# A change to a kernel

A Trainium2 kernel in raw Bass. Each change is traced through the code before it is run; then its result is given, and at the end why.

## The inputs

From the reference program:

~~~python
kernel_name = 'mk_xattn_ffn_d1_seqx_r4_cf50e4'
~~~

The reference program's inputs, by name, type and shape:

~~~text
x: float32 [2, 1024, 256]
ctx_1024: float32 [2, 77, 256]
mask_1xSxS2_ff0: float32 [1, 1024, 77]
L0_xattn_kernel_q: float32 [256, 256]
L0_xattn_bias_q: float32 [256]
L0_xattn_kernel_k: float32 [256, 256]
L0_xattn_bias_k: float32 [256]
L0_xattn_kernel_v: float32 [256, 256]
L0_xattn_bias_v: float32 [256]
L0_ffn_gate_w: float32 [256, 32]
L0_ffn_shared_gate_w: float32 [256, 512]
L0_ffn_shared_up_w: float32 [256, 512]
L0_ffn_shared_down_w: float32 [512, 256]
L0_ffn_routed_gate_w: float32 [32, 256, 512]
L0_ffn_routed_up_w: float32 [32, 256, 512]
L0_ffn_routed_down_w: float32 [32, 512, 256]
~~~

## The kernel

This version passes the check below. Parts that the changes do not touch are left out, as marked.

~~~python
from contextlib import ExitStack
import concourse.bass as bass
from concourse import mybir
ALU = mybir.AluOpType
ACT = mybir.ActivationFunctionType
AX = mybir.AxisListType
F32 = mybir.dt.float32
BF16 = mybir.dt.bfloat16
I32 = mybir.dt.int32
U32 = mybir.dt.uint32
P = 128
def build_cross_attention_moe(nc, x, ctx_in, mask, wq, bq, wk, bk, wv, bv, gate_w,
                              sh_gate_w, sh_up_w, sh_down_w, ex_gate_w, ex_up_w, ex_down_w, out):
    B, S, D = x.shape
    KV = ctx_in.shape[1]
    NE = gate_w.shape[1]
    FF = sh_gate_w.shape[1]
    T = B * S
    NT = T // P
    NTB = S // P
    NU = NT // 2
    KD = D // P
    KF = FF // P
    GT = 512
    NG = T // GT
    HALVES = 2
    LW = P // HALVES
    MAX_CHUNKS = NE + (T - NE) // LW
    MAX_PAIRS = (MAX_CHUNKS + 1) // 2
    FH, DH = FF // HALVES, D // HALVES
    RING = 8
    SORTED_RING = 4
    EPS = 1e-5
    SCALE = float(D) ** -0.5
    LOG_LW = LW.bit_length() - 1
# ... lines 36 to 39 left out
    sorted_rows = nc.dram_tensor("sorted_rows", [T, D], F32, kind="Internal").ap()
    sorted_t = sorted_rows.rearrange("(i p) d -> p i d", p=P)
    slot_rows = nc.dram_tensor("slot_rows", [2 * MAX_PAIRS * LW, D], F32, kind="Internal").ap()
    slot_c = slot_rows.rearrange("(c t) (a d) -> c a t d", t=LW, a=HALVES)
    with ExitStack() as st:
        def sb(name, shape, dt=F32):
            return st.enter_context(nc.sbuf_tensor(name, shape, dt))
        def sem(name):
            return st.enter_context(nc.semaphore(name))
        bank = [st.enter_context(nc.psum_tensor(f"bank{i}", [P, 512], F32)) for i in range(8)]
        ident = sb("ident", [P, P])
        before = sb("before", [P, P], BF16)
# ... lines 52 to 60 left out
        def carve(parts, *shape):
            n = 1
            for s_ in shape:
                n *= s_
            a = taken[0]
            taken[0] += n
            assert taken[0] <= 2 * KF * GT
            view = h_place[0:parts, a:a + n]
            if len(shape) == 2:
                view = view.rearrange("p (a b) -> p a b", a=shape[0])
            return view
        h_s = h_place[:].rearrange("p (g m t) -> p g m t", g=2, m=KF)
# ... lines 73 to 88 left out
        x1 = sb("x1", [P, NT, D])
        xs_flat = sb("xs_flat", [P, KD * (T + LW)])
        xn = xs_flat[:, 0:NT * D].rearrange("p (i d) -> p i d", i=NT)
# ... lines 92 to 109 left out
        xnT = sb("xnT", [P, KD, T])
# ... lines 111 to 113 left out
        half_tanh = sb("half_tanh", [P, NT])
        score = sb("score", [P, NT])
# ... lines 116 to 135 left out
        shg = sb("shg", [P, KD, FF])
        shu = sb("shu", [P, KD, FF])
        shd = sb("shd", [P, KF, D])
# ... lines 139 to 153 left out
        shared_in = sem("shared_in")
# ... lines 155 to 179 left out
        x1_ready = sem("x1_ready")
        ln2_stats = sem("ln2_stats")
        rstd2_ready = sem("rstd2_ready")
        xn2_ready = sem("xn2_ready")
        tE = sem("tE")
        xnT_ready = sem("xnT_ready")
        gate_ready = sem("gate_ready")
        top_ready = sem("top_ready")
        tanh_ready = sem("tanh_ready")
        xs_ready = sem("xs_ready")
        onehot_ready = sem("onehot_ready")
        ranks_ready = sem("ranks_ready")
        pos_ready = sem("pos_ready")
        slot_ready = sem("slot_ready")
        begin_done = sem("begin_done")
        tX = sem("tX")
        xsT_ready = sem("xsT_ready")
        table_ready = sem("table_ready")
        sh_gu = sem("sh_gu")
        sh_silu = sem("sh_silu")
        sh_h = sem("sh_h")
        sh_down = sem("sh_down")
        residual_ready = sem("residual_ready")
        x_ready = sem("x_ready")
        g_done = sem("g_done")
        u_done = sem("u_done")
        silu_done = sem("silu_done")
        h_ready = sem("h_ready")
        hT_done = sem("hT_done")
        hT_ready = sem("hT_ready")
        down_done = sem("down_done")
        y_ready = sem("y_ready")
        sum_ready = sem("sum_ready")
        pool_waited = sem("pool_waited")
        PARTS = "p (t n) -> p t n"
        FLAT = "p a b -> p (a b)"
        FREE1, FREE2, FREE_H = 1, 2, 4
        def pair_count(eng):
            return eng.value_load(pair_n[0:1, 0:1], min_val=NE // 2, max_val=MAX_PAIRS)
        block = st.enter_context(nc.Block())
        @block.sync
        def _(sp):
            def load_expert(e, s):
                sp.dma_start(ring_gu[:, s, 0], ex_gate_w[bass.ds(e, 1)].rearrange("a (k p) f -> p (a k) f", p=P)).then_inc(gu_in[s], 16)
                sp.dma_start(ring_gu[:, s, 1], ex_up_w[bass.ds(e, 1)].rearrange("a (k p) f -> p (a k) f", p=P)).then_inc(gu_in[s], 16)
                sp.dma_start(ring_d[:, s], ex_down_w[bass.ds(e, 1)].rearrange("a (m p) d -> p (a m) d", p=P)).then_inc(d_in[s], 16)
            sp.dma_start(x1[:, 0:4], x_t[:, 0:4]).then_inc(x_in[0], 16)
            sp.dma_start(ctx_sb, ctx_in.rearrange("b k d -> k b d")).then_inc(ctx_w_in, 16)
            for dst, src in ((wk_sb, wk), (wq_sb, wq), (wv_sb, wv)):
                sp.dma_start(dst, src.rearrange("(k p) d -> p k d", p=P)).then_inc(ctx_w_in, 16)
            for dst, src in ((bq_row, bq), (bk_row, bk), (bv_row, bv)):
                sp.dma_start(dst[:], src.rearrange("(a d) -> a d", a=1)).then_inc(ctx_w_in, 16)
            sp.dma_start(mask_sb, mask[0].rearrange("(i p) k -> p i k", p=P)).then_inc(mask_in, 16)
            for g in range(1, 4):
                sp.dma_start(x1[:, 4 * g:4 * g + 4], x_t[:, 4 * g:4 * g + 4]).then_inc(x_in[g], 16)
            sp.dma_start(gate_sb[:], gate_w.rearrange("(k p) e -> p k e", p=P)).then_inc(gate_in, 16)
            sp.dma_start(shg[:], sh_gate_w.rearrange("(k p) f -> p k f", p=P)).then_inc(shared_in, 16)
            sp.dma_start(shu[:], sh_up_w.rearrange("(k p) f -> p k f", p=P)).then_inc(shared_in, 16)
            sp.dma_start(shd[:], sh_down_w.rearrange("(m p) d -> p m d", p=P)).then_inc(shared_in, 16)
            for s in range(RING):
                load_expert(s, s)
            sp.wait_ge(scattered, 16 * NT)
            sp.wait_ge(slot_ready, 2)
            for u in range(NU):
                b = u % SORTED_RING
                if u >= SORTED_RING:
                    sp.wait_ge(tX, u - SORTED_RING + 1)
                sp.dma_start(sorted_pair[b], sorted_t[:, 2 * u:2 * u + 2]).then_inc(sorted_in[b], 16)
            sp.wait_ge(table_ready, 2)
            with sp.Fori(0, NE // RING - 1) as it:
                for s in range(RING):
                    e = RING * it + s
                    end = sp.value_load(chunk_end[0:1, bass.ds(e, 1)], min_val=1, max_val=MAX_CHUNKS)
                    sp.wait_ge(down_done, HALVES * end)
                    load_expert(e + RING, s)
            for u in range(NU):
                sp.wait_ge(sum_ready, u + 1)
                sp.dma_start(out_t[:, 2 * u:2 * u + 2], x1[:, 2 * u:2 * u + 2]).then_inc(out_done, 16)
            sp.wait_ge(out_done, 16 * NU)
        @block.gpsimd
        def _(pool):
            steps = [0]
            def step(ins):
                steps[0] += 1
                ins.then_inc(pool_step, 1)
                pool.wait_ge(pool_step, steps[0])
            g_ = nc.gpsimd
            step(g_.memset(ident[:], 0.0))
            g_.affine_select(out=ident[:], in_=ident[:], compare_op=ALU.not_equal, fill=1.0, base=0,
                             pattern=[[-1, P]], channel_multiplier=1).then_inc(consts, 1)
            g_.memset(ones_row[:], 1.0).then_inc(consts, 1)
            g_.memset(power[:], -0.5).then_inc(consts, 1)
            step(g_.memset(zeros[:], 0.0))
            g_.dma_start(slot_rows[NE * LW:].rearrange("(p r) d -> p r d", p=P),
                         zeros[:].to_broadcast([P, (2 * MAX_PAIRS - NE) * LW // P, D])).then_inc(zeros_out, 16)
            pool.wait_ge(consts, 3)
            for g in range(4):
                a = 4 * g
                pool.wait_ge(ln1_stats, 4 * g + 4)
                step(g_.tensor_scalar(var1[:, a:a + 4], mv1[:, a:a + 4, 1], EPS, None, ALU.add))
                step(g_.tensor_tensor(rstd1[:, a:a + 4], var1[:, a:a + 4], power[:, 0:4], ALU.pow))
                step(g_.tensor_tensor(shift1[:, a:a + 4], mv1[:, a:a + 4, 0], rstd1[:, a:a + 4], ALU.mult))
                g_.tensor_scalar(shift1[:, a:a + 4], shift1[:, a:a + 4], -1.0, None, ALU.mult).then_inc(rstd1_ready, 1)
            g_.memset(ones_bf[:], 1.0).then_inc(consts, 1)
            step(g_.memset(before[:], 0.0))
            g_.affine_select(out=before[:], in_=before[:], compare_op=ALU.is_ge, fill=1.0, base=0,
                             pattern=[[-1, P]], channel_multiplier=1).then_inc(consts, 1)
            g_.iota(iota_row[:], pattern=[[1, P]], base=0, channel_multiplier=0,
                    allow_small_or_imprecise_dtypes=True).then_inc(consts, 1)
            g_.iota(iota_p[:], pattern=[[0, 1]], base=0, channel_multiplier=1,
                    allow_small_or_imprecise_dtypes=True).then_inc(consts, 1)
            g_.memset(ones_scan[:], 1.0).then_inc(consts, 1)
            def rstd_2(u):
                a = 2 * u
                pool.wait_ge(ln2_stats, 2 * u + 2)
                step(g_.tensor_scalar(var2[:, a:a + 2], mv2[:, a:a + 2, 1], EPS, None, ALU.add))
                g_.tensor_tensor(rstd2[:, a:a + 2], var2[:, a:a + 2], power[:, 0:2], ALU.pow).then_inc(rstd2_ready, 1)
            def scaled(u):
                a = 2 * u
                pool.wait_ge(tanh_ready, u + 1)
                step(g_.tensor_scalar(score[:, a:a + 2], half_tanh[:, a:a + 2], 0.5, 0.5, ALU.mult, ALU.add))
                pool.wait_ge(tE, u + 1)
                for i in (a, a + 1):
                    g_.tensor_scalar(xn[:, i], xn[:, i], score[:, i:i + 1], None, ALU.mult).then_inc(xs_ready, 1)
            for t in range(4, NU + 7):
                if 0 <= t - 7 < NU:
                    scaled(t - 7)
                if 0 <= t - 4 < NU:
                    rstd_2(t - 4)
            pool.wait_ge(xs_ready, NT)
            pool.wait_ge(pos_ready, 1)
            for i in range(NT):
                g_.indirect_dma_start(
                    out=sorted_rows, out_offset=bass.IndirectOffsetOnAxis(ap=pos[:, i:i + 1], axis=0),
                    in_=xn[:, i, :], in_offset=None).then_inc(scattered, 16)
            pool.wait_ge(scattered, 16 * NT)
            g_.memset(xsT[:, :, T:T + LW], 0.0).then_inc(xsT_ready, 1)
            pool.wait_ge(table_ready, 2)
            pairs = pair_count(pool)
            for q in (0, 1):
                pool.wait_ge(y_stored[q], 16 * pairs)
            pool.sem_inc(pool_waited, 1)
            for i in range(NT):
                g_.indirect_dma_start(
                    out=y_t[:, i, :], out_offset=None, in_=slot_rows,
                    in_offset=bass.IndirectOffsetOnAxis(ap=slot_i[:, i:i + 1], axis=0)).then_inc(y_in[i // 2], 16)
        @block.vector
        def _(dve):
            v = nc.vector
            steps = [0]
            def step(ins):
                steps[0] += 1
                ins.then_inc(dve_step, 1)
                dve.wait_ge(dve_step, steps[0])
            def layer_stats(u, stats, mv, done):
                a = 2 * u
                steps[0] += 1
                v.bn_stats(stats[:, a], x1[:, a]).then_inc(dve_step, 1)
                step(v.bn_stats(stats[:, a + 1], x1[:, a + 1]))
                for i in (a, a + 1):
                    v.bn_aggr(mv[:, i], stats[:, i]).then_inc(done, 1)
            def stage_mask(u):
                a = 2 * u
                dve.wait_ge(logits_ready, u + 1)
                c = 2 * (u % 3)
                if u >= 3:
                    dve.wait_ge(tP, u - 2)
                step(v.tensor_tensor(probs[:, c:c + 2], bank[1][:, 0:2 * KV].rearrange(PARTS, t=2),
                                     mask_b[:, a // NTB, a % NTB:a % NTB + 2], ALU.add))
                v.tensor_reduce(nmax[:, a:a + 2], probs[:, c:c + 2], AX.X, ALU.max, negate=True).then_inc(s_ready, 1)
            def stage_x1(u):
                a = 2 * u
                dve.wait_ge(p_ready, 2 * u + 2)
                step(v.reciprocal(rsum[:, a:a + 2], psum_p[:, a:a + 2]))
                dve.wait_ge(av_ready, u + 1)
                dve.wait_ge(xn_ready, 2 * u + 2)
                for j in (0, 1):
                    v.scalar_tensor_tensor(out=x1[:, a + j], in0=bank[3][:, j * D:(j + 1) * D],
                                           scalar=rsum[:, a + j:a + j + 1], in1=x1[:, a + j],
                                           op0=ALU.mult, op1=ALU.add).then_inc(x1_ready, 1)
                dve.wait_ge(x1_ready, 2 * u + 2)
                layer_stats(u, stats2, mv2, ln2_stats)
            def stage_xn2(u):
                a = 2 * u
                dve.wait_ge(rstd2_ready, u + 1)
                dve.wait_ge(tA, u + 1)
                for i in (a, a + 1):
                    v.tensor_scalar(xn[:, i], x1[:, i], mv2[:, i, 0:1], rstd2[:, i:i + 1],
                                    ALU.subtract, ALU.mult).then_inc(xn2_ready, 1)
            def stage_top(u):
                a = 2 * u
                dve.wait_ge(gate_ready, u + 1)
                for j in (0, 1):
                    g = bank[5][:, j * NE:(j + 1) * NE]
                    step(v.max(top8[:, a + j], g))
                    v.max_index(idx8[:, a + j], top8[:, a + j], g).then_inc(top_ready, 1)
            for u in (0, 1):
                dve.wait_ge(x_in[0], 16)
                layer_stats(u, stats1, mv1, ln1_stats)
            dve.wait_ge(prep_pe, 1)
            v.tensor_copy(ctxT.rearrange("p k n -> p (k n)"), bank[6][:, 0:KD * B * KV]).then_inc(prep_dve, 1)
            dve.wait_ge(prep_pe, 4)
            v.tensor_copy(kT.rearrange("p k n -> p (k n)"), bank[5][:, 0:KD * B * KV]).then_inc(prep_dve, 1)
            for u in range(2, 4):
                dve.wait_ge(x_in[u // 2], 16)
                layer_stats(u, stats1, mv1, ln1_stats)
            dve.wait_ge(prep_pe, 6)
            step(v.tensor_scalar(bias_k[:], bank[1][:, 0:B * KV], SCALE, None, ALU.mult))
            dve.wait_ge(mask_in, 16)
            for b in range(B):
                v.tensor_tensor(mask_b[:, b], mask_sb,
                                bias_k[:, b * KV:(b + 1) * KV].rearrange("p (a k) -> p a k", a=1).to_broadcast([P, NTB, KV]),
                                ALU.add).then_inc(prep_dve, 1)
            for u in range(4, NU):
                dve.wait_ge(x_in[u // 2], 16)
                layer_stats(u, stats1, mv1, ln1_stats)
            dve.wait_ge(prep_dve, 4)
            for t in range(2, NU + 6):
                if 0 <= t - 5 < NU:
                    stage_xn2(t - 5)
                if 0 <= t - 4 < NU:
                    stage_x1(t - 4)
                if 0 <= t - 6 < NU:
                    stage_top(t - 6)
                if 0 <= t - 2 < NU:
                    stage_mask(t - 2)
            dve.wait_ge(top_ready, NT)
            dve.wait_ge(consts, 8)
            step(v.tensor_copy(expert_f[:], idx8[:, :, 0]))
            v.tensor_tensor(onehot[:], iota_row[:, 0:NE].rearrange("p (a e) -> p a e", a=1).to_broadcast([P, NT, NE]),
                            expert_f[:].rearrange("p (i a) -> p i a", a=1).to_broadcast([P, NT, NE]),
                            ALU.is_equal).then_inc(onehot_ready, 1)
            dve.wait_ge(onehot_ready, 1)
            dve.wait_ge(ranks_ready, 1)
            step(v.tensor_copy(tot, bank[7][:].rearrange("p (i e) -> p e i", e=NE)))
            step(v.tensor_tensor_scan(first.rearrange(FLAT), ones_scan[:], tot.rearrange(FLAT), 0.0,
                                      ALU.mult, ALU.add))
            step(v.tensor_tensor(first, first, tot, ALU.subtract))
            step(v.tensor_tensor(place, bank[6][:].rearrange("p (i e) -> p i e", e=NE),
                                 first.rearrange("p e i -> p i e"), ALU.add))
            step(v.tensor_tensor(place, place, onehot[:], ALU.mult))
            step(v.tensor_reduce(pos_f[:], place, AX.X, ALU.add))
            v.tensor_copy(pos[:], pos_f[:]).then_inc(pos_ready, 1)
# ... lines 423 to 427 left out
            steps[0] += 1
            v.tensor_tensor_scan(chunk_cum[:], ones_scan[:, 0:NE], chunk_f[:], 0.0, ALU.mult, ALU.add).then_inc(dve_step, 1)
            step(v.scalar_tensor_tensor(out=padding[:], in0=chunk_f[:], scalar=float(LW), in1=count_f[:],
                                        op0=ALU.mult, op1=ALU.subtract))
# ... lines 432 to 437 left out
            v.tensor_copy(slot_i[:], slot_f[:]).then_inc(slot_ready, 1)
            step(v.tensor_scalar(done_before[:], chunk_cum[:], iota_p[:], None, ALU.is_le))
            step(v.tensor_tensor(done_before[:], done_before[:], padding[:], ALU.mult))
            step(v.tensor_reduce(begin_f[:], done_before[:], AX.X, ALU.add))
            v.scalar_tensor_tensor(out=begin_f[:], in0=iota_p[:], scalar=float(LW), in1=begin_f[:],
                                   op0=ALU.mult, op1=ALU.subtract).then_inc(slot_ready, 1)
            step(v.tensor_scalar(pair_f[:, 0:1], chunk_cum[0:1, NE - 1:NE], 1.0, None, ALU.add))
            step(v.tensor_copy(pair_n[:, 0:1], pair_f[:, 0:1]))
            step(v.tensor_scalar(pair_n[:, 0:1], pair_n[:, 0:1], 1, None, ALU.arith_shift_right))
            step(v.tensor_copy(pair_f[:, 0:1], pair_n[:, 0:1]))
            step(v.scalar_tensor_tensor(out=pair_f[:, 1:2], in0=pair_f[:, 0:1], scalar=2.0, in1=chunk_cum[0:1, NE - 1:NE],
                                        op0=ALU.mult, op1=ALU.subtract))
            step(v.tensor_copy(pair_n[:, 1:2], pair_f[:, 1:2]))
            v.tensor_copy(chunk_end[:], chunk_cum[0:1]).then_inc(table_ready, 1)
            v.tensor_tensor(chunk_first[:], chunk_cum[0:1], chunk_f[0:1], ALU.subtract).then_inc(table_ready, 1)
            with dve.Fori(0, NG // 2) as it:
                def shared_h(g2, m):
                    n = KF * g2 + m
                    dve.wait_ge(sh_silu, 2 * KF * it + n + 1)
                    v.tensor_tensor(h_s[:, g2, m], h_s[:, g2, m], bank[2 + n % 2][:], ALU.mult).then_inc(sh_h, 1)
                def shared_residual(w):
                    dve.wait_ge(sh_down, 4 * it + w + 1 + FREE_H)
                    rows = x1[:, bass.ds(2 * (4 * it + w), 2)]
                    v.tensor_tensor(rows, bank[4 + w % 2][:].rearrange(PARTS, t=2), rows, ALU.add).then_inc(residual_ready, 1)
                for m in range(KF):
                    shared_h(0, m)
                shared_h(1, 0)
                shared_h(1, 1)
                shared_residual(0)
                shared_residual(1)
                shared_h(1, 2)
                shared_h(1, 3)
                shared_residual(2)
                shared_residual(3)
            dve.wait_ge(begin_done, 1)
            step(v.tensor_scalar(begin[:], bank[0][0:1, 0:P], float(T), None, ALU.min))
            def take_x(c):
                col = dve.value_load(begin[0:1, bass.ds(c, 1)], min_val=0, max_val=T)
                dve.wait_ge(u_done, HALVES * c)
                v.tensor_copy(x_c, xsT[:, :, bass.ds(col, LW)]).then_inc(x_ready, 1)
            def gated(c):
                dve.wait_ge(silu_done, c + 1)
                dve.wait_ge(u_done, HALVES * (c + 1))
                v.tensor_tensor(h_r, h_r, bank[1][:, 0:FH], ALU.mult).then_inc(h_ready, 1)
            def take_y(c, q, n_stored):
                dve.wait_ge(down_done, HALVES * (c + 1))
                if n_stored is not None:
                    dve.wait_ge(y_stored[q], 16 * n_stored)
                v.tensor_copy(y_c[:, q], bank[4][:, 0:DH]).then_inc(y_ready, 1)
            dve.wait_ge(xsT_ready, NU + 1)
            pairs = pair_count(dve)
# ... lines 489 to 502 left out
            dve.wait_ge(y_stored[0], 16 * pairs)
            v.tensor_copy(y_c[:, 1], bank[4][:, 0:DH]).then_inc(y_ready, 1)
            for u in range(NU):
                dve.wait_ge(y_in[u], 32)
                v.tensor_tensor(x1[:, 2 * u:2 * u + 2], x1[:, 2 * u:2 * u + 2], y_t[:, 2 * u:2 * u + 2], ALU.add).then_inc(sum_ready, 1)
        @block.scalar
        def _(act):
            a_ = nc.scalar
            act.wait_ge(prep_pe, 2)
            a_.copy(wqT.rearrange("p k n -> p (k n)"), bank[7][:]).then_inc(prep_act, 1)
            act.wait_ge(prep_pe, 3)
            a_.copy(bq_wide.rearrange("p k n -> p (k n)"), bank[4][:, 0:KD * P]).then_inc(prep_act, 1)
            def normalise(u):
                act.wait_ge(rstd1_ready, u // 2 + 1)
                for i in (0, 1):
                    n = 2 * u + i
                    a_.activation(xn[:, n], x1[:, n], ACT.Identity, bias=shift1[:, n:n + 1],
                                  scale=rstd1[:, n:n + 1]).then_inc(xn_ready, 1)
            def keep_normT(u):
                act.wait_ge(tA, u + 1)
                if u >= 2:
                    act.wait_ge(logits_ready, u - 1)
                a_.copy(pairT[:, u % 2].rearrange("p j k c -> p (j k c)"), bank[0][:]).then_inc(pairT_ready, 1)
            def exponentials(u):
                act.wait_ge(s_ready, u + 1)
                for i in (2 * u, 2 * u + 1):
                    p_i = probs[:, 2 * (u % 3) + i % 2]
                    a_.activation(p_i, p_i, ACT.Exp, bias=nmax[:, i:i + 1],
                                  accum_out=psum_p[:, i:i + 1]).then_inc(p_ready, 1)
            def keep_probsT(u):
                act.wait_ge(tP, u + 1)
                if u >= 2:
                    act.wait_ge(av_ready, u - 1)
                a_.copy(pT[:, u % 2].rearrange("p j c -> p (j c)"), bank[2][0:KV, 0:2 * P]).then_inc(pT_ready, 1)
            def keep_norm2T(u):
                act.wait_ge(tE, u + 1)
                a_.copy(xnT[:, :, 2 * P * u:2 * P * (u + 1)].rearrange("p k (j c) -> p j k c", j=2),
                        bank[4][:].rearrange("p (j k c) -> p j k c", j=2, k=KD)).then_inc(xnT_ready, 1)
            def top_tanh(u):
                act.wait_ge(top_ready, 2 * u + 2)
                a_.activation(half_tanh[:, 2 * u:2 * u + 2], top8[:, 2 * u:2 * u + 2, 0], ACT.Tanh,
                              scale=0.5).then_inc(tanh_ready, 1)
            normalise(0)
            act.wait_ge(prep_pe, 5)
            a_.copy(v_sb[:].rearrange("p k n -> p (k n)"), bank[3][0:KV, 0:B * D]).then_inc(prep_act, 1)
            act.wait_ge(prep_pe, 7)
            a_.mul(qk[:].rearrange("p k n -> p (k n)"), bank[2][:, 0:KD * B * KV], SCALE).then_inc(prep_act, 1)
            for t in range(1, NU + 8):
                if 0 <= t - 3 < NU:
                    exponentials(t - 3)
                if t < NU:
                    normalise(t)
                if 0 <= t - 1 < NU:
                    keep_normT(t - 1)
                if 0 <= t - 5 < NU:
                    keep_norm2T(t - 5)
                if 0 <= t - 3 < NU:
                    keep_probsT(t - 3)
                if 0 <= t - 7 < NU:
                    top_tanh(t - 7)
            with act.Fori(0, NG // 2) as it:
                for n in range(2 * KF):
                    act.wait_ge(sh_gu, 2 * KF * it + n + 1)
                    if n % KF == 0:
                        act.wait_ge(sh_down, 4 * it + 2 * (n // KF) - 4 + 2 + FREE_H)
                    a_.activation(h_s[:, n // KF, n % KF], bank[n % 2][:], ACT.Silu).then_inc(sh_silu, 1)
            act.wait_ge(xsT_ready, 1)
            for u in range(NU):
                act.wait_ge(tX, u + 1)
                a_.copy(xsT[:, :, 2 * P * u:2 * P * (u + 1)].rearrange("p k (j c) -> p j k c", j=2),
                        bank[6 + u % 2][:].rearrange("p (j k c) -> p j k c", j=2, k=KD)).then_inc(xsT_ready, 1)
            def silu(c):
                act.wait_ge(g_done, HALVES * (c + 1))
                act.wait_ge(hT_done, c)
                a_.activation(h_r, bank[0][:, 0:FH], ACT.Silu).then_inc(silu_done, 1)
            def keep_hT(c):
                act.wait_ge(hT_done, c + 1)
                act.wait_ge(down_done, HALVES * c)
                a_.copy(hT.rearrange(FLAT), bank[3][:, 0:FH]).then_inc(hT_ready, 1)
            def store_y(c, q):
                act.wait_ge(y_ready, c + 1 + FREE1)
                act.dma_start(slot_c[bass.ds(c, 1)].rearrange("c a t d -> (c a) t d"), y_c[:, q]).then_inc(y_stored[q], 16)
            act.wait_ge(table_ready, 2)
            pairs = pair_count(act)
            silu(0)
            keep_hT(0)
            silu(1)
            keep_hT(1)
            act.wait_ge(zeros_out, 16)
            store_y(0, 0)
            with act.Fori(1, pairs) as p:
                silu(2 * p)
                keep_hT(2 * p)
                store_y(2 * p - 1, 1)
                silu(2 * p + 1)
                keep_hT(2 * p + 1)
                store_y(2 * p, 0)
            last = pairs * 2 - 1
            act.wait_ge(y_ready, 2 * pairs + FREE1)
            act.dma_start(slot_c[bass.ds(last, 1)].rearrange("c a t d -> (c a) t d"), y_c[:, 1]).then_inc(y_stored[1], 16)
        @block.tensor
        def _(pe):
            te = nc.tensor
            for s_, n in ((sh_h, FREE2), (sh_down, FREE_H), (y_ready, FREE1)):
                pe.sem_inc(s_, n)
            pe.wait_ge(consts, 3)
            pe.wait_ge(ctx_w_in, 16 * 7)
            for k in range(KD):
                for b in range(B):
                    c = (k * B + b) * KV
                    ins = te.transpose(bank[6][:, c:c + KV], ctx_sb[:, b, k * P:(k + 1) * P], ident[0:KV, 0:KV])
            ins.then_inc(prep_pe, 1)
            for dk in range(KD):
                for ik in range(KD):
                    ins = te.transpose(bank[7][:, dk * D + ik * P:dk * D + (ik + 1) * P],
                                       wq_sb[:, ik, dk * P:(dk + 1) * P], ident[:])
            ins.then_inc(prep_pe, 1)
            for dk in range(KD):
                ins = te.matmul(bank[4][:, dk * P:(dk + 1) * P], bq_row[:, dk * P:(dk + 1) * P],
                                ones_row[:, 0:P], start=True, stop=True)
            ins.then_inc(prep_pe, 1)
# ... lines 624 to 645 left out
            ins.then_inc(prep_pe, 1)
            def transpose_pair(dst, src, a, done):
                for j in (0, 1):
                    for k in range(KD):
                        c = (j * KD + k) * P
                        ins = te.transpose(dst[:, c:c + P], src[:, a + j, k * P:(k + 1) * P], ident[:])
                ins.then_inc(done, 1)
            def norm_transposes(u):
                pe.wait_ge(xn_ready, 2 * u + 2)
                if u:
                    pe.wait_ge(pairT_ready, u)
                transpose_pair(bank[0], xn, 2 * u, tA)
            def logits(u):
                pe.wait_ge(pairT_ready, u + 1)
                if u:
                    pe.wait_ge(s_ready, u)
                b = 2 * u // NTB
                for j in (0, 1):
                    for k in range(KD):
                        ins = te.matmul(bank[1][:, j * KV:(j + 1) * KV], pairT[:, u % 2, j, k],
                                        qk[:, k, b * KV:(b + 1) * KV], start=(k == 0), stop=(k == KD - 1))
                ins.then_inc(logits_ready, 1)
            def probs_transposes(u):
                pe.wait_ge(p_ready, 2 * u + 2)
                if u:
                    pe.wait_ge(pT_ready, u)
                for j in (0, 1):
                    ins = te.transpose(bank[2][0:KV, j * P:(j + 1) * P], probs[:, 2 * (u % 3) + j], ident[:])
                ins.then_inc(tP, 1)
            def attend(u):
                pe.wait_ge(pT_ready, u + 1)
                if u:
                    pe.wait_ge(x1_ready, 2 * u)
                for j in (0, 1):
                    ins = te.matmul(bank[3][:, j * D:(j + 1) * D], pT[:, u % 2, j], v_sb[:, 2 * u // NTB],
                                    start=True, stop=True)
                ins.then_inc(av_ready, 1)
            def norm2_transposes(u):
                pe.wait_ge(xn2_ready, 2 * u + 2)
                if u:
                    pe.wait_ge(xnT_ready, u)
                transpose_pair(bank[4], xn, 2 * u, tE)
            def gates(u):
                pe.wait_ge(xnT_ready, u + 1)
                if u:
                    pe.wait_ge(top_ready, 2 * u)
                for j in (0, 1):
                    for k in range(KD):
                        ins = te.matmul(bank[5][:, j * NE:(j + 1) * NE], xnT[:, k, (2 * u + j) * P:(2 * u + j + 1) * P],
                                        gate_sb[:, k], start=(k == 0), stop=(k == KD - 1))
                ins.then_inc(gate_ready, 1)
            pe.wait_ge(prep_act, 4)
            pe.wait_ge(prep_dve, 4)
            pe.wait_ge(gate_in, 16)
            for t in range(1, NU + 6):
                if 0 <= t - 4 < NU:
                    attend(t - 4)
                if 0 <= t - 6 < NU:
                    gates(t - 6)
                if 0 <= t - 2 < NU:
                    logits(t - 2)
                if 0 <= t - 1 < NU:
                    norm_transposes(t - 1)
                if 0 <= t - 5 < NU:
                    norm2_transposes(t - 5)
                if 0 <= t - 3 < NU:
                    probs_transposes(t - 3)
            pe.wait_ge(onehot_ready, 1)
            pe.wait_ge(consts, 8)
            te.matmul(bank[6][:], before[:], onehot[:].rearrange("p i e -> p (i e)"), start=True, stop=True)
            te.matmul(bank[7][:], ones_bf[:], onehot[:].rearrange("p i e -> p (i e)"), start=True, stop=True).then_inc(ranks_ready, 1)
            pe.wait_ge(shared_in, 48)
            with pe.Fori(0, NG // 2) as it:
                def shared_up(g2, m):
                    n = KF * g2 + m
                    pe.wait_ge(sh_h, 2 * KF * it + n - 2 + 1 + FREE2)
                    tok = bass.ds((2 * it + g2) * GT, GT)
                    for w, b in ((shg, 0), (shu, 2)):
                        for k in range(KD):
                            ins = te.matmul(bank[b + n % 2][:], w[:, k, m * P:(m + 1) * P], xnT[:, k, tok],
                                            start=(k == 0), stop=(k == KD - 1))
                    ins.then_inc(sh_gu, 1)
                def shared_down(g2):
                    pe.wait_ge(sh_h, 2 * KF * it + KF * (g2 + 1) + FREE2)
                    for w in (2 * g2, 2 * g2 + 1):
                        if w >= 2:
                            pe.wait_ge(residual_ready, 4 * it + w - 1)
                        else:
                            pe.wait_ge(residual_ready, 4 * it)
                        for j in (0, 1):
                            c = (2 * (w - 2 * g2) + j) * P
                            for m in range(KF):
                                ins = te.matmul(bank[4 + w % 2][:, j * D:(j + 1) * D], h_s[:, g2, m, c:c + P],
                                                shd[:, m], start=(m == 0), stop=(m == KF - 1))
                        ins.then_inc(sh_down, 1)
                for m in range(KF):
                    shared_up(0, m)
                shared_up(1, 0)
                shared_up(1, 1)
                shared_down(0)
                shared_up(1, 2)
                shared_up(1, 3)
                shared_down(1)
            pe.wait_ge(residual_ready, NU)
            pe.wait_ge(slot_ready, 2)
            te.matmul(bank[0][0:1, 0:P], begin_f[:], ident[:], start=True, stop=True).then_inc(begin_done, 1)
            for u in range(NU):
                b = u % SORTED_RING
                pe.wait_ge(sorted_in[b], 16 * (u // SORTED_RING + 1))
                if u >= 2:
                    pe.wait_ge(xsT_ready, u)
                transpose_pair(bank[6 + u % 2], sorted_pair[b], 0, tX)
            def gate_up(c, s):
                pe.wait_ge(x_ready, c + 1)
                for w, done in ((0, g_done), (1, u_done)):
                    for k in range(KD):
                        for a in range(HALVES):
                            ins = te.matmul(bank[w][a * LW:(a + 1) * LW, 0:FH], x_c[:, k],
                                            ring_gu[:, s, w, k, a * FH:(a + 1) * FH],
                                            start=(k == 0), stop=(k == KD - 1))
                            if k == KD - 1:
                                ins.then_inc(done, 1)
            def down_of(n, s):
                pe.wait_ge(hT_ready, n)
                pe.wait_ge(y_ready, n)
                for m in range(KF):
                    mh, mp = m // (KF // HALVES), m % (KF // HALVES)
                    for a in range(HALVES):
                        ins = te.matmul(bank[4][a * LW:(a + 1) * LW, 0:DH], hT[:, mp, mh * LW:(mh + 1) * LW],
                                        ring_d[:, s, m, a * DH:(a + 1) * DH],
                                        start=(m == 0), stop=(m == KF - 1))
                        if m == KF - 1:
                            ins.then_inc(down_done, 1)
            def h_transposes(c):
                pe.wait_ge(h_ready, c + 1)
                for m in range(KF // HALVES):
                    ins = te.transpose(bank[3][:, m * P:(m + 1) * P], h_r[:, m * P:(m + 1) * P], ident[:])
                ins.then_inc(hT_done, 1)
            pe.wait_ge(table_ready, 2)
            with pe.Fori(0, NE // RING) as it:
                for s in range(RING):
                    e = RING * it + s
                    if s == 0:
                        c0 = pe.value_load(chunk_first[0:1, bass.ds(e, 1)], min_val=0, max_val=MAX_CHUNKS - 1)
                    pe.wait_ge(gu_in[s], 32 * it + 32)
                    gate_up(c0, s)
                    end = pe.value_load(chunk_end[0:1, bass.ds(e, 1)], min_val=1, max_val=MAX_CHUNKS)
                    if s:
                        down_of(c0, s - 1)
                    else:
                        with pe.If(it > 0):
                            down_of(c0, RING - 1)
                    pe.wait_ge(d_in[s], 16 * it + 16)
                    h_transposes(c0)
                    with pe.If(c0 + 1 < end):
# ... lines 801 to 815 left out
_INS = ["x", "ctx_1024", "mask_1xSxS2_ff0", "L0_xattn_kernel_q", "L0_xattn_bias_q", "L0_xattn_kernel_k",
# ... lines 817 to 819 left out
def kernel(**inputs):
# ... lines 821 to 826 left out
    for name in _INS:
        a = _np.ascontiguousarray(inputs[name])
        arrays[f"in_{name}_dram"] = a
        args.append(nc.dram_tensor(f"in_{name}_dram", a.shape, _mybir.dt.from_np(a.dtype), kind="ExternalInput").ap())
    shape = inputs["x"].shape
    args.append(nc.dram_tensor("out_0_dram", shape, _mybir.dt.float32, kind="ExternalOutput").ap())
# ... lines 833 to 836 left out
~~~

## The check

Each version is built for the chip and then run in the instruction-level simulator with its race detector on. The run must end, and the outputs must be finite and agree with the reference within bounds. A version can fail by a data race, a semaphore race, a deadlock, NaN or inf, wrong values, a read of memory that it has not written, or a refusal by the build. The simulator fills memory that was never written with NaN and refuses most reads of bytes that still belong to an earlier tile. The race detector takes semaphore waits and drains, with what follows from them, as order. Queue order serves between TensorE's matmuls and transposes, except in the row-tile case below; on another engine it does not order a compute instruction's write after an earlier compute instruction's read, whatever the distance. It also counts as data races, when nothing orders them, two engines on one PSUM bank and 32-partition quadrant, reads included; two matmuls from different row tiles of one tiling mode into one bank and quadrant; and two Pool instructions in which different Q7 cores both read or both write the same 16 partitions, the cores being counted from each operand's start partition. A wait on an engine's compute instruction covers its earlier compute instructions. Most reads of SBUF or PSUM bytes last written under another tensor's name are refused, padding included.

## Change 1, to the kernel above

~~~diff
--- before.py
+++ after.py
@@ -186,6 +186,7 @@
         gate_ready = sem("gate_ready")
         top_ready = sem("top_ready")
         tanh_ready = sem("tanh_ready")
+        score_ready = sem("score_ready")
         xs_ready = sem("xs_ready")
         onehot_ready = sem("onehot_ready")
         ranks_ready = sem("ranks_ready")
@@ -196,7 +197,7 @@
         xsT_ready = sem("xsT_ready")
         table_ready = sem("table_ready")
         sh_gu = sem("sh_gu")
-        sh_silu = sem("sh_silu")
+        sh_tanh = sem("sh_tanh")
         sh_h = sem("sh_h")
         sh_down = sem("sh_down")
         residual_ready = sem("residual_ready")
@@ -213,7 +214,10 @@
         pool_waited = sem("pool_waited")
         PARTS = "p (t n) -> p t n"
         FLAT = "p a b -> p (a b)"
-        FREE1, FREE2, FREE_H = 1, 2, 4
+        FREE1 = 1
+        EARLY_PARTS = {7: (0,), 8: (1,), 9: (2,), 10: (3, 4), 11: (5,), 12: (6,), 13: (7,)}
+        def shared_banks(n):
+            return (bank[6], bank[7]) if n < 2 * KF else (bank[n % 2], bank[2 + n % 2])
         def pair_count(eng):
             return eng.value_load(pair_n[0:1, 0:1], min_val=NE // 2, max_val=MAX_PAIRS)
         block = st.enter_context(nc.Block())
@@ -294,18 +298,15 @@
                 pool.wait_ge(ln2_stats, 2 * u + 2)
                 step(g_.tensor_scalar(var2[:, a:a + 2], mv2[:, a:a + 2, 1], EPS, None, ALU.add))
                 g_.tensor_tensor(rstd2[:, a:a + 2], var2[:, a:a + 2], power[:, 0:2], ALU.pow).then_inc(rstd2_ready, 1)
-            def scaled(u):
+            def scores(u):
                 a = 2 * u
                 pool.wait_ge(tanh_ready, u + 1)
-                step(g_.tensor_scalar(score[:, a:a + 2], half_tanh[:, a:a + 2], 0.5, 0.5, ALU.mult, ALU.add))
-                pool.wait_ge(tE, u + 1)
-                for i in (a, a + 1):
-                    g_.tensor_scalar(xn[:, i], xn[:, i], score[:, i:i + 1], None, ALU.mult).then_inc(xs_ready, 1)
+                g_.tensor_scalar(score[:, a:a + 2], half_tanh[:, a:a + 2], 0.5, 0.5, ALU.mult, ALU.add).then_inc(score_ready, 1)
             for t in range(4, NU + 7):
-                if 0 <= t - 7 < NU:
-                    scaled(t - 7)
                 if 0 <= t - 4 < NU:
                     rstd_2(t - 4)
+                if 0 <= t - 7 < NU:
+                    scores(t - 7)
             pool.wait_ge(xs_ready, NT)
             pool.wait_ge(pos_ready, 1)
             for i in range(NT):
@@ -373,6 +374,16 @@
                     g = bank[5][:, j * NE:(j + 1) * NE]
                     step(v.max(top8[:, a + j], g))
                     v.max_index(idx8[:, a + j], top8[:, a + j], g).then_inc(top_ready, 1)
+            def shared_h(n):
+                h = h_s[:, n // KF % 2, n % KF]
+                g, u = shared_banks(n)
+                dve.wait_ge(sh_tanh, n + 1)
+                step(v.scalar_tensor_tensor(out=h, in0=h, scalar=1.0, in1=g[:], op0=ALU.add, op1=ALU.mult))
+                v.scalar_tensor_tensor(out=h, in0=h, scalar=0.5, in1=u[:], op0=ALU.mult, op1=ALU.mult).then_inc(sh_h, 1)
+            def shared_residual(w):
+                dve.wait_ge(sh_down, w + 1)
+                rows = x1[:, 2 * w:2 * w + 2]
+                v.tensor_tensor(rows, bank[4 + w % 2][:].rearrange(PARTS, t=2), rows, ALU.add).then_inc(residual_ready, 1)
             for u in (0, 1):
                 dve.wait_ge(x_in[0], 16)
                 layer_stats(u, stats1, mv1, ln1_stats)
@@ -394,15 +405,17 @@
                 dve.wait_ge(x_in[u // 2], 16)
                 layer_stats(u, stats1, mv1, ln1_stats)
             dve.wait_ge(prep_dve, 4)
-            for t in range(2, NU + 6):
-                if 0 <= t - 5 < NU:
-                    stage_xn2(t - 5)
+            for t in range(2, NU + 7):
                 if 0 <= t - 4 < NU:
                     stage_x1(t - 4)
                 if 0 <= t - 6 < NU:
                     stage_top(t - 6)
                 if 0 <= t - 2 < NU:
                     stage_mask(t - 2)
+                if 0 <= t - 4 < NU:
+                    stage_xn2(t - 4)
+                for n in EARLY_PARTS.get(t, ()):
+                    shared_h(n)
             dve.wait_ge(top_ready, NT)
             dve.wait_ge(consts, 8)
             step(v.tensor_copy(expert_f[:], idx8[:, :, 0]))
@@ -450,25 +463,16 @@
             step(v.tensor_copy(pair_n[:, 1:2], pair_f[:, 1:2]))
             v.tensor_copy(chunk_end[:], chunk_cum[0:1]).then_inc(table_ready, 1)
             v.tensor_tensor(chunk_first[:], chunk_cum[0:1], chunk_f[0:1], ALU.subtract).then_inc(table_ready, 1)
-            with dve.Fori(0, NG // 2) as it:
-                def shared_h(g2, m):
-                    n = KF * g2 + m
-                    dve.wait_ge(sh_silu, 2 * KF * it + n + 1)
-                    v.tensor_tensor(h_s[:, g2, m], h_s[:, g2, m], bank[2 + n % 2][:], ALU.mult).then_inc(sh_h, 1)
-                def shared_residual(w):
-                    dve.wait_ge(sh_down, 4 * it + w + 1 + FREE_H)
-                    rows = x1[:, bass.ds(2 * (4 * it + w), 2)]
-                    v.tensor_tensor(rows, bank[4 + w % 2][:].rearrange(PARTS, t=2), rows, ALU.add).then_inc(residual_ready, 1)
-                for m in range(KF):
-                    shared_h(0, m)
-                shared_h(1, 0)
-                shared_h(1, 1)
-                shared_residual(0)
-                shared_residual(1)
-                shared_h(1, 2)
-                shared_h(1, 3)
-                shared_residual(2)
-                shared_residual(3)
+            shared_residual(0)
+            shared_residual(1)
+            for n in range(2 * KF, 3 * KF):
+                shared_h(n)
+            shared_residual(2)
+            shared_residual(3)
+            for n in range(3 * KF, 4 * KF):
+                shared_h(n)
+            for w in range(4, NU):
+                shared_residual(w)
             dve.wait_ge(begin_done, 1)
             step(v.tensor_scalar(begin[:], bank[0][0:1, 0:P], float(T), None, ALU.min))
             def take_x(c):
@@ -547,25 +551,36 @@
             a_.copy(v_sb[:].rearrange("p k n -> p (k n)"), bank[3][0:KV, 0:B * D]).then_inc(prep_act, 1)
             act.wait_ge(prep_pe, 7)
             a_.mul(qk[:].rearrange("p k n -> p (k n)"), bank[2][:, 0:KD * B * KV], SCALE).then_inc(prep_act, 1)
+            def scaled(u):
+                act.wait_ge(score_ready, u + 1)
+                act.wait_ge(tE, u + 1)
+                for n in (2 * u, 2 * u + 1):
+                    a_.activation(xn[:, n], xn[:, n], ACT.Copy, scale=score[:, n:n + 1]).then_inc(xs_ready, 1)
+            def shared_tanh(n):
+                act.wait_ge(sh_gu, n + 1)
+                if n % KF == 0 and n >= 2 * KF:
+                    act.wait_ge(sh_down, 2 * (n // KF - 2) + 2)
+                a_.activation(h_s[:, n // KF % 2, n % KF], shared_banks(n)[0][:], ACT.Tanh, scale=0.5).then_inc(sh_tanh, 1)
             for t in range(1, NU + 8):
                 if 0 <= t - 3 < NU:
                     exponentials(t - 3)
+                if 0 <= t - 5 < NU:
+                    keep_norm2T(t - 5)
+                if 0 <= t - 1 < NU:
+                    keep_normT(t - 1)
                 if t < NU:
                     normalise(t)
-                if 0 <= t - 1 < NU:
-                    keep_normT(t - 1)
-                if 0 <= t - 5 < NU:
-                    keep_norm2T(t - 5)
                 if 0 <= t - 3 < NU:
                     keep_probsT(t - 3)
+                if 0 <= t - 8 < NU:
+                    scaled(t - 8)
                 if 0 <= t - 7 < NU:
                     top_tanh(t - 7)
-            with act.Fori(0, NG // 2) as it:
-                for n in range(2 * KF):
-                    act.wait_ge(sh_gu, 2 * KF * it + n + 1)
-                    if n % KF == 0:
-                        act.wait_ge(sh_down, 4 * it + 2 * (n // KF) - 4 + 2 + FREE_H)
-                    a_.activation(h_s[:, n // KF, n % KF], bank[n % 2][:], ACT.Silu).then_inc(sh_silu, 1)
+                for n in EARLY_PARTS.get(t, ()):
+                    shared_tanh(n)
+            scaled(NU - 1)
+            for n in range(2 * KF, 4 * KF):
+                shared_tanh(n)
             act.wait_ge(xsT_ready, 1)
             for u in range(NU):
                 act.wait_ge(tX, u + 1)
@@ -603,8 +618,7 @@
         @block.tensor
         def _(pe):
             te = nc.tensor
-            for s_, n in ((sh_h, FREE2), (sh_down, FREE_H), (y_ready, FREE1)):
-                pe.sem_inc(s_, n)
+            pe.sem_inc(y_ready, FREE1)
             pe.wait_ge(consts, 3)
             pe.wait_ge(ctx_w_in, 16 * 7)
             for k in range(KD):
@@ -697,55 +711,59 @@
             pe.wait_ge(prep_act, 4)
             pe.wait_ge(prep_dve, 4)
             pe.wait_ge(gate_in, 16)
-            for t in range(1, NU + 6):
+            def shared_up(n):
+                g, m = n // KF, n % KF
+                if 1 <= n < 2 * KF:
+                    pe.wait_ge(sh_h, n)
+                elif n >= 2 * KF + 2:
+                    pe.wait_ge(sh_h, n - 1)
+                pe.wait_ge(xnT_ready, 2 * g + 2)
+                for w, dst in zip((shg, shu), shared_banks(n)):
+                    for k in range(KD):
+                        ins = te.matmul(dst[:], w[:, k, m * P:(m + 1) * P], xnT[:, k, g * GT:(g + 1) * GT],
+                                        start=(k == 0), stop=(k == KD - 1))
+                ins.then_inc(sh_gu, 1)
+            def shared_down(g):
+                pe.wait_ge(sh_h, KF * (g + 1))
+                for w in (2 * g, 2 * g + 1):
+                    if w >= 2:
+                        pe.wait_ge(residual_ready, w - 1)
+                    for j in (0, 1):
+                        c = (2 * (w % 2) + j) * P
+                        for m in range(KF):
+                            ins = te.matmul(bank[4 + w % 2][:, j * D:(j + 1) * D], h_s[:, g % 2, m, c:c + P],
+                                            shd[:, m], start=(m == 0), stop=(m == KF - 1))
+                    ins.then_inc(sh_down, 1)
+            for t in range(1, NU + 7):
                 if 0 <= t - 4 < NU:
                     attend(t - 4)
+                if t == min(EARLY_PARTS):
+                    pe.wait_ge(shared_in, 48)
+                if 0 <= t - 5 < NU:
+                    norm2_transposes(t - 5)
+                if 0 <= t - 2 < NU:
+                    logits(t - 2)
                 if 0 <= t - 6 < NU:
                     gates(t - 6)
-                if 0 <= t - 2 < NU:
-                    logits(t - 2)
                 if 0 <= t - 1 < NU:
                     norm_transposes(t - 1)
-                if 0 <= t - 5 < NU:
-                    norm2_transposes(t - 5)
                 if 0 <= t - 3 < NU:
                     probs_transposes(t - 3)
+                for n in EARLY_PARTS.get(t, ()):
+                    shared_up(n)
             pe.wait_ge(onehot_ready, 1)
+            pe.wait_ge(sh_h, 2 * KF)
             pe.wait_ge(consts, 8)
             te.matmul(bank[6][:], before[:], onehot[:].rearrange("p i e -> p (i e)"), start=True, stop=True)
             te.matmul(bank[7][:], ones_bf[:], onehot[:].rearrange("p i e -> p (i e)"), start=True, stop=True).then_inc(ranks_ready, 1)
-            pe.wait_ge(shared_in, 48)
-            with pe.Fori(0, NG // 2) as it:
-                def shared_up(g2, m):
-                    n = KF * g2 + m
-                    pe.wait_ge(sh_h, 2 * KF * it + n - 2 + 1 + FREE2)
-                    tok = bass.ds((2 * it + g2) * GT, GT)
-                    for w, b in ((shg, 0), (shu, 2)):
-                        for k in range(KD):
-                            ins = te.matmul(bank[b + n % 2][:], w[:, k, m * P:(m + 1) * P], xnT[:, k, tok],
-                                            start=(k == 0), stop=(k == KD - 1))
-                    ins.then_inc(sh_gu, 1)
-                def shared_down(g2):
-                    pe.wait_ge(sh_h, 2 * KF * it + KF * (g2 + 1) + FREE2)
-                    for w in (2 * g2, 2 * g2 + 1):
-                        if w >= 2:
-                            pe.wait_ge(residual_ready, 4 * it + w - 1)
-                        else:
-                            pe.wait_ge(residual_ready, 4 * it)
-                        for j in (0, 1):
-                            c = (2 * (w - 2 * g2) + j) * P
-                            for m in range(KF):
-                                ins = te.matmul(bank[4 + w % 2][:, j * D:(j + 1) * D], h_s[:, g2, m, c:c + P],
-                                                shd[:, m], start=(m == 0), stop=(m == KF - 1))
-                        ins.then_inc(sh_down, 1)
-                for m in range(KF):
-                    shared_up(0, m)
-                shared_up(1, 0)
-                shared_up(1, 1)
-                shared_down(0)
-                shared_up(1, 2)
-                shared_up(1, 3)
-                shared_down(1)
+            shared_down(0)
+            for n in range(2 * KF, 3 * KF):
+                shared_up(n)
+            shared_down(1)
+            for n in range(3 * KF, 4 * KF):
+                shared_up(n)
+            shared_down(2)
+            shared_down(3)
             pe.wait_ge(residual_ready, NU)
             pe.wait_ge(slot_ready, 2)
             te.matmul(bank[0][0:1, 0:P], begin_f[:], ident[:], start=True, stop=True).then_inc(begin_done, 1)
~~~

### Trace

1. The diff in order.
 - Semaphores: `score_ready` is new, and `sh_tanh` replaces `sh_silu`.
 - Constants: FREE2 and FREE_H are dropped. `EARLY_PARTS` and `shared_banks` are added (banks 6/7 for n < 2*KF, else n%2 and 2+n%2).
 - Pool: `scaled` becomes `scores`, which writes only `score`. `rstd_2` moves ahead of it.
 - DVE: `shared_h(n)` is two scalar_tensor_tensor ops on `h_s` and two banks. `shared_residual(w)` is added, `stage_xn2` runs one trip earlier, and the Fori is unrolled.
 - ACT: `scaled(u)` writes `xn` in place and increments `xs_ready`. `shared_tanh(n)` writes `h_s`. The trip is reordered, and tail calls follow the loop.
 - PE: the `sh_h` and `sh_down` sem_incs are dropped. `shared_up`/`shared_down` go static with early parts at t=7..13, and a `sh_h` wait precedes the rank matmuls.

2. Sizes. `x_in` covers four groups of four tiles, so NT=16 and NU=8. `transpose_pair` fills 512 columns, so KD=2 and D=256. The old calls reach m=3, so KF=4. GT=512 gives NG=4, hence n=0..15 and w=0..7.

3. Is the constants hunk consistent? Without FREE2, `shared_up` waits `sh_h` n for n=1..7, nothing extra for n=8,9, and n-1 from n=10. `FREE1` stays through `pe.sem_inc(y_ready, FREE1)`. `sh_h` and `sh_down` now start at zero, and every new wait counts from zero. This closes.

4. Pool hunk. At t=7 Pool does rstd_2(3), then scores(0), which waits `tanh_ready` 1 from ACT's top_tanh(0) at t=7. That one waits `top_ready` 2 from DVE at t=6. The last trip, t=14, gives scores(7). `score` is written once per pair and published by `score_ready`. No cycle appears.

5. DVE trip order. Does xn2(u) in the trip of x1(u) read settled bytes? `stage_x1` waits `x1_ready` 2u+2. xn2 waits `rstd2_ready` u+1, and Pool gives that only after `ln2_stats` 2u+2, so mv2 has landed. `tA` u+1 covers the PE read of old `xn`. Fine.

6. `shared_h` arithmetic: (tanh(g/2)+1)*g, then *0.5*u, equals silu(g)*u. Each op has one SBUF and one PSUM input, within the Trainium skill's VectorE limit of a single PSUM tensor input. `step` orders the in-place second op.

7. Banks 6/7 for n=0..7. `shared_up(n)` waits `sh_h` n, so DVE has finished both banks of n-1, and ACT's read of bank 6 precedes through `sh_tanh`. Prep readers of 6/7 are behind `prep_act`/`prep_dve` 4. The rank matmuls wait `sh_h` 8. Closed by those waits.

8. Banks 0..3 at n=8..11. Bank 0: logits(7) waited `pairT_ready` 8. Bank 1: probs_transposes(7) waited `p_ready` 16, which follows `s_ready` 8. Bank 2: attend(7) waited `pT_ready` 8. Bank 3: norm2_transposes(7) waited `xn2_ready` 16, behind x1(7). n=10 reuses banks 0/2 after `sh_h` 9. Bank 4 is covered by `xnT_ready` 8 and bank 5 by `onehot_ready`.

9. `h_s` reuse. n=8 writes slot 0 after `sh_down` 2 (w=0,1). n=12 writes slot 1 after `sh_down` 4. `shared_down(1)` follows shared_up(11), which needs only `sh_h` 10. `shared_down(3)` waits `sh_h` 16, and w=7 waits `residual_ready` 6. DVE finishes h(12..15) before residual(4), so no circle forms.

10. Is early `h_s` writing safe against carved views of `h_place`? The visible prep users end behind `prep_act`/`prep_dve` 4, which PE waits for before `sh_gu`. The carve lines are left out, so any long-lived carved view cannot be judged.

11. Trip t=10 with parts 3 and 4. PE up(3), ACT tanh(3), DVE h(3) gives `sh_h` 4. PE up(4) then proceeds, with `xnT_ready` 4 already met. At t=7 PE's wait on `shared_in` 48 is fed by SP loads that need no compute. Closes.

12. ACT trip order. keep_norm2T(t-5) needs PE's norm2_transposes(t-5), second in its trip, which needs DVE xn2(t-5) from trip t-1. keep_normT(t-1) needs normalise(t-1), issued last trip. scaled(t-8) needs `score_ready` t-7 from Pool's trip t-1. No deadlock. Copy takes a [P,1] scale, and the skill's ScalarE page allows per-partition scale operands.

13. How many times does `scaled(u)` run? The ACT loop header is unchanged: `for t in range(1, NU + 8)`, so t=1..15. The guard is `if 0 <= t - 8 < NU`. At t=8, scaled(0); at t=12, scaled(4); at t=15, t-8=7 is below 8, so scaled(7) runs inside the loop. After the loop comes `scaled(NU - 1)`, again scaled(7). Does an in-loop guard exclude t=15? None does, since 15 is in range(1, 16). Pair 7 is therefore processed twice.

14. Consequences. The second call's waits, `score_ready` 8 and `tE` 8, are already met. It performs `xn[:, 14] = xn[:, 14] * score` and the same for 15 again, in place. `xs_ready` goes 16, then 17 and 18. Pool waits `pool.wait_ge(xs_ready, NT)`, that is 16, met by the first scaled(7). It then waits `pos_ready` 1 and issues the indirect DMAs reading xn[:, 14] and xn[:, 15].

15. Does anything else order the second ACT writes before those DMA reads? `pos_ready` comes from DVE after `ranks_ready`, `onehot_ready` and `top_ready`. DVE's last ACT wait before it is `sh_tanh` 8, at t=13. `shared_tanh(8)` follows the duplicate, but DVE waits for it only after `pos_ready`. The duplicate writes and the scatter reads of tiles 14 and 15 are thus unordered on every schedule. The second ACT call also reads tiles just written by the same engine with no wait on `xs_ready` between.

16. Is it also a semaphore race? All `xs_ready` increments come from ACT in its own order, so value 16 names one instruction. Not clearly one. If timing lets the duplicate land before the scatter, the top-1 rows of tiles 14 and 15 carry score squared, which is wrong values.

17. Weighing. Shared-expert banks, counts and slots close. The carved views remain unseen. The certain fault is the duplicated scaled(7): its writes to xn tiles 14/15 race with the scatter DMA, and squared scores stand behind that. The race detector should report a data race first.

Verdict before the run: it fails with a data race (chance of passing: 4 in 100).

### Result

The version failed with a data race.

~~~text
RaceCondition: Single-core race (core 0)
READ(xs_flat) without proper synchronization with prior op WRITE(xs_flat) which is Activation instruction #91, but this READ is only synchronized with Activation instructions through #90.
Prior Instruction I-1343 : ACT Activation wait:S[tE]>=8 out=[dt.float32@xs_flat_set+3584:[[4224, 128], [1, 256]]] in=[dt.float32@xs_flat_set+3584:[[4224, 128], [1, 256]], 0, dt.float32@score_set+14:[[16, 128], [1, 1]], 0] func=ActivationFunctionType.Copy  update:S[xs_ready]++1
Current Instruction I-1347 : ACT Activation wait:S[tE]>=8 out=[dt.float32@xs_flat_set+3584:[[4224, 128], [1, 256]]] in=[dt.float32@xs_flat_set+3584:[[4224, 128], [1, 256]], 0, dt.float32@score_set+14:[[16, 128], [1, 1]], 0] func=ActivationFunctionType.Copy  update:S[xs_ready]++1
~~~

## Trying a fix

Step 13 found this fault, and step 15 its unguarded read. I-1343 is the in-loop `scaled(7)` write and I-1347 the tail call's read: offset 3584 = 14*256 is `xn[:, 14]`, `score_set+14` its scale. The read is covered only through #90, not the write, #91.

~~~diff
--- before.py
+++ after.py
@@ -579,5 +579,4 @@
                 for n in EARLY_PARTS.get(t, ()):
                     shared_tanh(n)
-            scaled(NU - 1)
             for n in range(2 * KF, 4 * KF):
                 shared_tanh(n)
~~~

With the tail call gone, trips 8 to 15 scale pairs 0 to 7 once each, `xs_ready` ends at 16 = NT, and Pool's wait covers every write that the scatter reads. No wait loses an increment. What remains is a hidden second fault: the carve lines are not printed, so early `h_s` writes could meet a live view. The printed bank, slot and count waits close, which favours a pass. Chance of passing: 90 in 100.

The patched version passed the check.

The pass confirms that, once the tail call is gone, neither the reported read nor anything behind it fails the check; the patched version was not run on a chip. The patch cures the fault, adds no order and gives up nothing of the change: `scaled` stays on ACT, once per pair. The forecast's doubt about a live carved view did not come true in the simulator. The printed code shows no other doubled call.

## Why change 1 failed

An in-place scaling must run once per tile, and under this check a ScalarE read of bytes that ScalarE itself wrote needs a wait or a drain that covers that write. Before the change, Pool's `for t in range(4, NU + 7)` with guard `t - 7` called `scaled` once per pair, with no tail call.

A chip would be exposed too. By the code, `xs_ready` reaches 16 after the first call, so nothing orders the duplicate's writes against the scatter's reads, and rows scaled by the score squared could be sent. The failing version was not run on a chip. Separately, for ScalarE the Trainium skill's VectorE page reports a stale same-engine read where an accumulator output is used as the next op's `scale`; the read here is of a tensor input.

The trace in hindsight. The forecast was right. Step 13 decided it by running the guard at t = 15. Step 15 put the ACT-to-DMA race first and gave the reported pair, the second call reading "tiles just written by the same engine with no wait on `xs_ready` between", in its last sentence; step 17 named only the DMA pair.

Step 15's "DVE's last ACT wait before it is `sh_tanh` 8, at t=13" holds for the visible DVE lines: at t = 14 every guard is false and `EARLY_PARTS` has no entry.

The patched version's pass settles, for the simulator, step 10's doubt, which rested on left-out carve lines.

To carry over. When a pipelined call moves to another engine with a tail call after the loop, evaluate the guard at the loop's last trip; an in-place update that runs twice with no wait between the runs races with its own first write, and also with readers released by the first count, unless something else orders them.
